# A change to a kernel

A Trainium2 kernel in Tile. Each change is traced through the code before it is run; then its result is given, and at the end why.

## The inputs

From the reference program:

~~~python
kernel_name = 'mk_gps_d1_gnn_r8_d510b8'
~~~

The reference program's inputs, by name, type and shape:

~~~text
x: float32 [2500, 512]
src: int32 [42500]
dst: int32 [42500]
edge_type_8: int32 [42500]
L0_gnn_W_self: float32 [512, 512]
L0_gnn_b_self: float32 [512]
L0_gnn_W_rel: float32 [16, 512, 512]
L0_gnn_b_rel: float32 [16, 512]
L0_mix_qkv_w: float32 [1536, 512]
L0_mix_qkv_b: float32 [1536]
L0_mix_out_w: float32 [512, 512]
L0_mix_out_b: float32 [512]
L0_mix_ln_gamma: float32 [512]
L0_mix_ln_beta: float32 [512]
L0_ffn_Ins_tk: float32 [1, 16, 512]
L0_ffn_gate_w: float32 [512, 8]
L0_ffn_expert_w: float32 [8, 512, 512]
L0_ffn_expert_b: float32 [8, 512]
L0_ffn_gamma_w: float32 [8, 512]
L0_ffn_beta_w: float32 [8, 512, 512]
L0_ffn_rmod_w: float32 [512, 8]
~~~

## The kernel

This version passes the check below. Parts that the changes do not touch are left out, as marked.

~~~python
from contextlib import ExitStack, nullcontext
import concourse.bass as bass
import concourse.tile as tile
from concourse import mybir
from concourse.masks import make_identity, make_upper_triangular
from concourse._compat import with_exitstack
F32 = mybir.dt.float32
F32R = mybir.dt.float32r
F16 = mybir.dt.float16
I32 = mybir.dt.int32
AF = mybir.ActivationFunctionType
ALU = mybir.AluOpType
AX = mybir.AxisListType
ENG = mybir.EngineType
PSUM = bass.MemoryType.PSUM
DRAM = bass.MemoryType.DRAM
P = 128
N = 2500
D = 512
DC = D // P
NT = (N + P - 1) // P
NP = NT * P
LAST = N - (NT - 1) * P
G = 4
NG = NT // G
E2 = 42500
EP, EC = 125, 340
R = 8
HEADS = 8
NEX = 8
NI = 16
B = 32
NB = (N + B - 1) // B
Q = 5
CAP = Q * P
BT = P // B
NCH = NB * Q
NCOL = 400
# ... lines 39 to 50 stand in the diff
EPS_NORM = 1e-8
@with_exitstack
def gps_layer(ctx: ExitStack, tc: tile.TileContext, a: dict, out: bass.AP):
    nc = tc.nc
    ctx.enter_context(tc.manual_schedule(engines={ENG.PE, ENG.DVE, ENG.Activation, ENG.SP}))
    const = ctx.enter_context(tc.tile_pool(name="const", bufs=1))
    dram = ctx.enter_context(tc.tile_pool(name="dram", bufs=1, space=DRAM))
    table = [dram.tile([R * N, D], F32, name=f"table{h}") for h in range(2)]
    ent = [dram.tile([P * NCOL, 2], I32, name="ent0"), dram.tile([E2 + CAP, 2], I32, name="ent1")]
    raw0 = dram.tile([E2, 2], I32, name="raw0")
    acc_d = dram.tile([NP, D], F32, name="acc_d")
    base_d = dram.tile([NP, D], F32, name="base_d")
    bias_d = dram.tile([NEX, D], F32, name="bias_d")
    ident = const.tile([P, P], F32, name="ident")
    make_identity(nc, ident)
    eps_ln = const.tile([P, 1], F32, name="eps_ln")
    nc.gpsimd.memset(eps_ln, EPS_LN)
    ones = const.tile([P, P], F32, name="ones")
    nc.gpsimd.memset(ones, 1.0)
# ... lines 70 to 75 stand in the diff
    lng = const.tile([P, DC], F32, name="lng")
    lnb = const.tile([P, DC], F32, name="lnb")
    gam_b = const.tile([P, NEX], F32, name="gam_b")
    rgam_b = const.tile([P, NEX], F32, name="rgam_b")
    mv_all = const.tile([P, NT, 2], F32, name="mv_all")
    rstd_all = const.tile([P, NT], F32, name="rstd_all")
    rstd1 = const.tile([P, NT], F32, name="rstd1")
    murstd = const.tile([P, NT], F32, name="murstd")
    iota_h = const.tile([P, B], F32, name="iota_h")
    flag = const.tile([1, 1], I32, name="flag")
    es_x = ExitStack()
    es_m = ExitStack()
    more = es_m.enter_context(tc.tile_pool(name="more", bufs=1, side="right"))
    xn_pool = es_x.enter_context(tc.tile_pool(name="xnT", bufs=1, side="right"))
    lists = [(const, xn_pool)[h].tile([P, (NCOL, NCH)[h], 2], I32, name=f"list{h}")
             for h in range(2)]
    loc = [(const, xn_pool)[h].tile([P, NCH], F32, name=f"loc{h}") for h in range(2)]
    seg = ctx.enter_context(tc.tile_pool(name="seg", bufs=1))
    seg2 = ctx.enter_context(tc.tile_pool(name="seg2", bufs=2))
    seg_ps = ctx.enter_context(tc.tile_pool(name="seg_ps", bufs=2, space=PSUM))
    msgs = [(seg if i < 4 else more).tile([P, 2, D], F32, name=f"msg{i}")
            for i in range(4 + MORE)]
    def constants():
        nc.gpsimd.iota(lane_id, pattern=[[0, 1]], base=0, channel_multiplier=1,
# ... lines 100 to 105 stand in the diff
            nc.gpsimd.iota(t, pattern=[[B, NB], [0, Q]], base=0, channel_multiplier=0,
                           allow_small_or_imprecise_dtypes=True)
        nc.sync.dma_start(gate, a["gate"])
        nc.sync.dma_start(lng, a["ln_g"])
# ... lines 110 to 112 left out
    def tile_of(v, j):
        return v[j * P:(j + 1) * P, :]
# ... lines 115 to 120 left out
    def load_x(t, j):
        if rows_of(j) < P:
            nc.gpsimd.memset(t, 0.0)
        nc.sync.dma_start(t[:rows_of(j), :], a["x"][j * P:j * P + rows_of(j), :])
    def high(hi, x):
# ... lines 126 to 134 stand in the diff
        for c in range(DC):
            nc.tensor.matmul(ps, ll(c), rh(c), start=False, stop=stop and c == DC - 1,
                             skip_group_check=not stop)
    def together(i, group, reason):
# ... lines 139 to 146 stand in the diff
        ends.clear()
        for f in todo:
            g = f()
            if callable(g):
                ends.append(g)
        if end is not None:
            ends.append(end)
        for it in beside[:]:
            if next(it, END) is END:
                beside.remove(it)
        if now["placing"] is not None:
            now["room"] += us / PLACE[now["half"] is not None]
            while now["room"] >= 1.0:
                now["room"] -= 1.0
                if next(now["placing"], END) is END:
# ... lines 162 to 168 stand in the diff
                next(summing, END)
    def drain():
        while beside or ends:
            tick(0.0)
    def wait(n):
        for _ in range(n):
            yield
    def sort_messages(sp, sp2, pp):
        src = xn_pool.tile([EP, EC], I32, name="src")
        dst = sp.tile([EP, EC], I32, name="dst")
        nxt = sp.tile([EP, EC], I32, name="nxt")
        rel = sp.tile([EP, EC], I32, name="rel")
# ... lines 181 to 183 left out
        nc.gpsimd.iota(halves, pattern=[[1, NB + 1]], base=0, channel_multiplier=0,
                       allow_small_or_imprecise_dtypes=True)
# ... lines 186 to 195 left out
        yield from wait(3)
        down = sp.tile([EP, EC], F32, name="down")
        t = down.bitcast(I32)
# ... lines 199 to 227 left out
        base = sp.tile([EP, NB], F32, name="base")
        nc.vector.tensor_copy(base, pre)
        entries = []
        for h, (to, of) in enumerate(((src, dst), (dst, src))):
# ... lines 232 to 245 left out
        def windows():
# ... lines 247 to 273 left out
            yield from wait(2)
# ... lines 275 to 281 left out
        tails = iter(range(NB + 1))
        pos, pos_i, lane, place, over = down, nxt, rel, src, dst.bitcast(F32)
        nc.vector.memset(rank, -1.0)
        half = EC // 2
        one = ones[:EP, 0:1].to_broadcast([EP, half])
        for cols, n in ((slice(0, half), 3), (slice(half, EC), 2)):
            rk = rank[:, cols]
            for b0 in range(0, NB, n):
                bs = range(b0, min(b0 + n, NB))
                hots, ats = [], []
                for b in bs:
                    hots.append(sp2.tile([EP, half], F16, name="hot", bufs=4))
                    nc.vector.tensor_single_scalar(hots[-1], buckets[0][:, cols], float(b),
                                                   op=ALU.is_equal)
                for b, hot in zip(bs, hots):
                    ats.append(sp2.tile([EP, half], F16, name="at", bufs=4))
# ... lines 298 to 337 left out
    def hot_of(h, t):
        nb = min(BT, NB - t * BT)
        hot = seg2.tile([P, BT * Q, B], F32, name="hot")
        wide = [P, nb * Q, B]
        at = loc[h][:, t * BT * Q:t * BT * Q + nb * Q]
# ... lines 343 to 346 left out
    def gather(h, t, q):
# ... lines 348 to 358 left out
    def sums(h, begin, done):
# ... lines 360 to 370 left out
        for t in range(NT):
            nb = min(BT, NB - t * BT)
            ps = seg_ps.tile([P, D], F32, name="sum")
            more = begin(t, ps)
            for q in range(Q):
                ahead()
                msg = took.pop(0)
                for c in range(nb):
                    nc.tensor.matmul(ps[c * B:(c + 1) * B, :], hot[:, c * Q + q, :],
                                     msg[c // 2][:, c % 2, :],
                                     start=(q == 0 and more is None), stop=(q == Q - 1),
# ... lines 382 to 385 left out
                if q == Q - 1:
                    ends.append(lambda t=t, ps=ps, n=nb * B, more=more: done(t, ps, n, more))
                    hot = after
                yield
    own, looked = {}, set()
    def own_product(t, ps):
        s = slice(t * P, (t + 1) * P)
        product(ps, (lambda c: xh[:, c, s], lambda c: xl[:, c, s]),
                (lambda c: own["h"][:, c, :], lambda c: own["l"][:, c, :]), stop=False)
        return True
    def store_first(t, ps, rows, more):
        s = seg2.tile([P, D], F32, name="s")
        nc.vector.tensor_add(s, ps, own["b"])
        nc.sync.dma_start(tile_of(acc_d, t), s)
    def load_first(t, ps):
# ... lines 401 to 421 stand in the diff
        yield from sums(1, own_product, store_first)
        now["tails"] = True
        while now["half"] != 0:
            yield
        yield from sums(0, load_first, add_second)
        now["heads"] = True
    summing = all_sums()
    def sum_all(fl):
        with tc.If(fl > 0), tc.tile_pool(name="gen", bufs=1) as gp, \
                tc.tile_pool(name="gen_ps", bufs=2, space=PSUM) as pp:
            acc = gp.tile([P, NT, D], F32, name="acc")
            nc.sync.dma_start(acc, acc_d.rearrange("(t p) d -> p t d", p=P))
            with tc.For_i(0, EC, 1) as i:
                for h in range(2):
                    e = gp.tile([EP, 2], I32, name=f"e{h}")
# ... lines 437 to 444 left out
                    for t in range(NT):
                        hot = gp.tile([EP, P], F32, name=f"hot{h}", bufs=2)
                        nc.vector.tensor_scalar(hot, iota[:EP, :], float(t * P), to, op0=ALU.add,
                                                op1=ALU.is_equal)
                        ps = pp.tile([P, D], F32, name="gps")
                        nc.tensor.matmul(ps, hot, m, start=True, stop=True)
                        nc.vector.tensor_add(acc[:, t], acc[:, t], ps)
            nc.sync.dma_start(acc_d.rearrange("(t p) d -> p t d", p=P), acc)
    def ffn_constants():
        with tc.tile_pool(name="fc", bufs=1) as fp, \
                tc.tile_pool(name="fc_ps", bufs=1, space=PSUM) as pp:
# ... lines 456 to 467 left out
            yield from wait(3)
# ... lines 469 to 483 left out
            def fetch(k):
                h, c, d = k // 8, k % DC, slice(k // DC % 2 * 256, k // DC % 2 * 256 + 256)
                w = fp.tile([P, 4, 256], F32, name="beta", bufs=3)
                nc.sync.dma_start(
                    w, a["beta_w"][4 * h:4 * h + 4, :, c, d].rearrange("e p d -> p e d"))
                pieces.append((h, c, d, w))
# ... lines 490 to 513 left out
    def second_norm(g, tiles, mp, ps_of):
# ... lines 515 to 517 left out
        for jj in range(G):
            load_x(xs[jj], g * G + jj)
        yield from wait(2)
        for jj in range(G):
# ... lines 522 to 530 left out
        for jj in range(G):
# ... lines 532 to 537 left out
        last = None
        for c in range(DC + 1):
            if last is not None:
                low(*last)
            if c < DC:
# ... lines 543 to 550 left out
                last = zl[:, c, :], z, zh[:, c, :]
# ... lines 552 to 556 left out
    def query_weights():
        while not now["tails"]:
            yield
        yield from wait(2)
        nc.vector.tensor_single_scalar(rstd1, rstd_all, 1.0, op=ALU.add)
# ... lines 562 to 564 left out
        own["qh"] = wh = own["pool"].tile([P, DC, D], F32R, name="ownh")
        own["ql"] = wl = own["pool"].tile([P, DC, D], F32R, name="ownl")
        yield from split_weights(wh, wl, 0, own["stage"])
    def split_weights(wh, wl, i, stage):
# ... lines 569 to 571 left out
        yield from wait(2)
# ... lines 573 to 577 left out
    def transforms():
        with tc.tile_pool(name="rw", bufs=1, side="right") as rp, \
                tc.tile_pool(name="rh", bufs=3, side="right") as hp, \
                tc.tile_pool(name="rel_ps", bufs=3, space=PSUM) as pp:
            ready = {}
            def weights(k):
# ... lines 584 to 596 left out
                if k:
                    yield from wait(4)
# ... lines 599 to 606 left out
            def transform(k):
# ... lines 608 to 617 left out
                for j in range(NT):
# ... lines 619 to 621 left out
                    ps = pp.tile([P, D], F32, name="ps")
                    product(ps, (lambda c: xh[:, c, s], lambda c: xl[:, c, s]),
                            (lambda c: wh[:, c, :], lambda c: wl[:, c, :]))
                    def end(h=h, ps=ps, j=j):
                        if now["scan"]:
                            nc.scalar.copy(h[:, j % 2, :], ps)
                            nc.gpsimd.tensor_add(h[:, j % 2, :], h[:, j % 2, :], b)
                        else:
                            nc.vector.tensor_add(h[:, j % 2, :], ps, b)
                        if j % 2:
                            store(h, j // 2)
# ... lines 633 to 635 left out
            sorting = sort_messages(
                es_s.enter_context(tc.tile_pool(name="sort", bufs=1)),
                es_s.enter_context(tc.tile_pool(name="sort2", bufs=2)),
                es_s.enter_context(tc.tile_pool(name="sort_ps", bufs=1, space=PSUM)))
            with tc.tile_pool(name="ln", bufs=3) as lp, \
                    tc.tile_pool(name="ln_ps", bufs=2, space=PSUM) as lpp:
                xs, tps = {}, {}
# ... lines 643 to 659 left out
                        ps = tps[j] = lpp.tile([P, DC, P], F32, name="tps")
# ... lines 661 to 701 left out
            later = ffn_constants()
# ... lines 703 to 712 left out
            own["pool"] = es_w.enter_context(tc.tile_pool(name="own", bufs=1))
# ... lines 714 to 737 left out
                        lambda: zpp.tile([P, G * P], F32, name="ps"))
# ... lines 739 to 754 left out
    wp = es_q.enter_context(tc.tile_pool(name="mixw", bufs=1, side="right"))
# ... lines 756 to 760 left out
    EARLY = 3
    rec = {}
    ob = wp.tile([P, D], F32, name="ob")
    wo = {}
    def normalizers(part, mp, pp):
        groups = (range(EARLY), range(EARLY, NG))[part]
        ps = pp.tile([P, G * P], F32, name="ps")
# ... lines 768 to 774 left out
        hi, lo = rec[part] = [wp.tile([P, G * P], F32R, name=f"rec{2 * part + n}")
                              for n in range(2)]
        r = mp.tile([P, G * P], F32, name="kv1")
        nc.vector.tensor_single_scalar(r, ps, EPS_NORM, op=ALU.add)
# ... lines 779 to 784 left out
    def weighted(g, ps_of, n):
        hi, lo = rec[0 if g < EARLY else 1]
        for c in range(DC):
            ps = ps_of()
            s = slice(32 * c, 32 * c + 32)
            nc.tensor.matmul(ps, sel[s, g, :], hi[s, :], start=True, stop=False)
            nc.tensor.matmul(ps, sel[s, g, :], lo[s, :], start=False, stop=True)
            def end(c=c, ps=ps):
                if c == 0:
                    qh_of[g] = qh_t[:, g % 2]
                    ql_of[g] = queries_tile(F32R) if g else ql_t
                q, qh, ql = q_of[g][:, c, :], qh_of[g], ql_of[g]
                nc.vector.tensor_mul(q, q, ps)
                high(qh[:, c, :], q)
                return lambda: low(ql[:, c, :], q, qh[:, c, :])
            ends.append(end)
            if c % n == n - 1:
                yield
    def queries_keys_values():
        with tc.tile_pool(name="qkvw", bufs=1) as kw, tc.tile_pool(name="mix2", bufs=2) as mp, \
                tc.tile_pool(name="mix_ps", bufs=4, space=PSUM) as pp, \
                tc.tile_pool(name="kv_ps", bufs=1, space=PSUM) as kp:
            nc.sync.dma_start(ob, a["out_b"].partition_broadcast(P))
            bq = kw.tile([P, DC], F32, name="bq")
            nc.sync.dma_start(bq, a["q_b"])
            b_of = [None]
            for i in (1, 2):
                t = kw.tile([P, D], F32, name=f"b{i}")
                nc.sync.dma_start(t, a["qkv_b"][i * D:(i + 1) * D].partition_broadcast(P))
                b_of.append(t)
            bq1 = kw.tile([P, DC], F32, name="bq1")
            nc.vector.tensor_single_scalar(bq1, bq, 1.0, op=ALU.add)
            bqn = kw.tile([P, DC], F32, name="bqn")
            nc.vector.tensor_single_scalar(bqn, bq, -1.0, op=ALU.mult)
# ... lines 819 to 826 stand in the diff
            nc.vector.tensor_copy(sel.rearrange("k g (i p) -> k (g i) p", i=2),
                                  row[:, :2 * NG].unsqueeze(2).to_broadcast([P, 2 * NG, 64]))
            kvps = kp.tile([P, DC, P], F32, name="kvps")
            ksps = kp.tile([P, DC], F32, name="ksps")
            beside.append(split_weights(*w_of[1], 1, lambda: [
                mp.tile([P, D], F32, name=f"kv{1 + c % 2}") for c in range(DC)]))
            beside.append(split_weights(*w_of[2], 2, lambda: [
                wp.tile([P, D], F32, name=f"rec{c}") for c in range(DC)]))
            def update(j, k, v):
                rows = rows_of(j)
                for c in range(DC):
                    cs = slice(c * P, (c + 1) * P)
                    flags = dict(start=(j == 0 and c == 0), stop=(j == NT - 1 and c == DC - 1),
# ... lines 840 to 846 stand in the diff
                    lambda: pp.tile([P, G * P], F32, name="ps")))
            def queries(g):
                zh, zl = z_of[g]
                wh, wl = w_of[0]
                q_of[g] = queries_tile(F32)
                for c in range(DC):
                    ps = pp.tile([P, G * P], F32, name="ps")
                    cs = slice(c * P, (c + 1) * P)
                    product(ps, (lambda cc: wh[:, cc, cs], lambda cc: wl[:, cc, cs]),
                            (lambda cc: zh[:, cc, :], lambda cc: zl[:, cc, :]))
                    def end(ps=ps, c=c, g=g):
                        to = q_of[g][:, c, :]
                        ex = mp.tile([P, G * P], F32, name="ex")
                        nc.scalar.activation(ex, ps, AF.Relu, bias=bqn[:, c:c + 1], scale=-1.0)
                        nc.scalar.activation(to, ps, AF.Identity, bias=bq1[:, c:c + 1])
                        nc.scalar.activation(ex, ex, AF.Exp, scale=-1.0)
                        return lambda: nc.vector.tensor_tensor(to, to, ex, op=ALU.max)
                    tick(2.6, end)
            def keys_values(g):
                zh, zl = z_of[g]
                for jj in range(G):
                    s = slice(jj * P, (jj + 1) * P)
                    kv = []
                    for i in (1, 2):
                        ps = pp.tile([P, D], F32, name="ps")
                        wh, wl = w_of[i]
                        product(ps, (lambda cc: zh[:, cc, s], lambda cc: zl[:, cc, s]),
                                (lambda cc: wh[:, cc, :], lambda cc: wl[:, cc, :]))
                        t = mp.tile([P, D], F32, name=f"kv{i}")
                        kv.append(t)
                        def end(ps=ps, i=i, t=t):
                            nc.vector.tensor_add(t, ps, b_of[i])
                            if i == 1:
                                ex = mp.tile([P, D], F32, name="ex")
                                nc.scalar.activation(ex, t, AF.Relu, scale=-1.0)
# ... lines 882 to 895 stand in the diff
                    t = mp.tile([P, D], F32, name="xt", bufs=G)
# ... lines 897 to 903 stand in the diff
                        s = slice(64 * i, 64 * i + 64)
                        nc.vector.tensor_copy(ksd[s, c, 30 + i:31 + i], ksps[s, c:c + 1])
                        nc.vector.tensor_copy(kvb[s, c, s], kvps[s, c, s])
                yield
                both = normalizers(0, mp, pp)
                wo["h"] = woh = wp.tile([P, DC, D], F32R, name="w1h")
                wo["l"] = wol = wp.tile([P, DC, D], F32R, name="w1l")
                for c in range(DC):
                    ps = pp.tile([P, D], F32, name="ps")
                    nc.tensor.matmul(ps, kvb[:, c, :], w[c], start=True, stop=True)
                    def end(ps=ps, c=c):
                        high(woh[:, c, :], ps)
                        low(wol[:, c, :], ps, woh[:, c, :])
                    ends.append(end)
                    if c % 2:
# ... lines 919 to 924 stand in the diff
            norm(2)
            queries(1)
            keys_values(1)
# ... lines 928 to 932 left out
            beside.append(finish())
            queries(3)
            queries(4)
            tick(1.0)
# ... lines 937 to 951 stand in the diff
    top_hit = rt.tile([P, NT, 2, NEX], F32, name="top_hit", bufs=1)
    top_row = rt.tile([P, NT, 2], I32, name="top_row", bufs=1)
    node = rt.tile([P, NT], F32, name="node", bufs=1)
    valid = rt.tile([P, 1], F32, name="valid", bufs=1)
    biases = rt.tile([P, D], F32R, name="biases", bufs=1)
    cnt = rt.tile([P, NEX], F32, name="cnt", bufs=1)
    for t0, t1 in BATCHES:
        nc.gpsimd.iota(node[:, t0:t1], pattern=[[P, t1 - t0]], base=0,
# ... lines 960 to 965 stand in the diff
    WIDE = 2 * max(t1 - t0 for t0, t1 in BATCHES)
    def small(name, w=NEX, dt=F32):
        return rt.tile([P, w], dt, name=name, bufs=1)
    def look(t, x):
        mv = rt.tile([P, 2], F32, name="mv")
        rstd = rt.tile([P, 2], F32, name="rstd")
        stats(rt, x, mv)
        std(rstd[:, 0:1], mv[:, 1:2])
        yield
        z = rt.tile([P, D], F32, name="z")
        normalize(z, x, mv, rstd)
        yield
        ps = rt_ps.tile([P, DC, P], F32, name="tps", bufs=2)
# ... lines 979 to 981 left out
        fT = rt.tile([P, DC, P], F32, name="fT", bufs=1)
        nc.scalar.copy(fT, ps)
        yield
        for c in range(DC):
            nc.tensor.matmul(logits[:, t * NEX:(t + 1) * NEX], fT[:, c, :], gate[:, c, :],
                             start=(c == 0), stop=(c == DC - 1))
        looked.add(t)
    def normalize(z, x, mv, rstd):
        nc.vector.reciprocal(rstd[:, 0:1], rstd[:, 0:1])
        nc.vector.scalar_tensor_tensor(rstd[:, 1:2], mv[:, 0:1], -1.0, rstd[:, 0:1],
                                       op0=ALU.mult, op1=ALU.mult)
        nc.scalar.activation(z, x, AF.Identity, bias=rstd[:, 1:2], scale=rstd[:, 0:1])
    def router():
        for g in range(NG):
            ts = range(g * G, g * G + G)
            i = batch_of(ts[0])
            group = [P, G, NEX]
# ... lines 999 to 1003 left out
            def many(name, n=1, dt=F32):
                return rt.tile([P, n, G, NEX], dt, name=name, bufs=1)
# ... lines 1006 to 1018 left out
            for n in range(2):
                w, hit = top_w[:, ts[0]:ts[0] + G, n], chosen[:, n]
                nc.vector.tensor_reduce(w, prob, AX.X, ALU.max)
                nc.vector.tensor_tensor(hit, prob, over(w), op=ALU.is_equal)
                nc.vector.tensor_mul(hit, hit, rev.unsqueeze(1).to_broadcast(group))
                nc.vector.tensor_reduce(top, hit, AX.X, ALU.max)
                nc.vector.tensor_tensor(hit, hit, over(top), op=ALU.is_equal)
                if n == 0:
                    nc.vector.scalar_tensor_tensor(prob, hit, -2.0, prob, op0=ALU.mult,
                                                   op1=ALU.add)
            both = many("both")[:, 0]
            nc.vector.tensor_add(both, chosen[:, 0], chosen[:, 1])
            if g == NG - 1:
                nc.vector.tensor_mul(both[:, G - 1], both[:, G - 1],
                                     valid.to_broadcast([P, NEX]))
            yield
            k = NT * NEX + g % 2 * 2 * G * NEX
            cps = logits[:, k:k + 2 * G * NEX].rearrange("p (o t e) -> p o t e", o=2, e=NEX)
# ... lines 1037 to 1045 left out
            nc.vector.tensor_mul(pick, chosen, place.unsqueeze(1).to_broadcast([P, 2, G, NEX]))
            at = top_at[:, ts[0]:ts[0] + G, :].rearrange("p t n -> p n t")
            nc.vector.tensor_reduce(at, pick, AX.X, ALU.add)
            if ts[-1] + 1 == BATCHES[i][1]:
                yield from plan(i)
    shares = {}
    def shares_of(g):
        ts = slice(g * G, g * G + G)
        both = rt.tile([P, G, 2, NEX], F32, name="pick", bufs=1)
        nc.vector.tensor_mul(both, top_hit[:, ts],
                             top_w[:, ts].unsqueeze(3).to_broadcast([P, G, 2, NEX]))
        nc.vector.tensor_add(both[:, :, 0], both[:, :, 0], both[:, :, 1])
        share = rt.tile([P, G, 4, NEX], F32R, name="share", bufs=1)
        for n in (0, 1, 3):
            high(share[:, :, n, :], both[:, :, 0])
        low(share[:, :, 2, :], both[:, :, 0], share[:, :, 0, :])
        yield
        ps = rt_ps.tile([P, DC, P], F32, name="tps", bufs=2)[:, 0, :]
        nc.tensor.transpose(ps, share.bitcast(F32).rearrange("p t n e -> p (t n e)"), ident)
        yield
        shares[g] = rt.tile([P, P], F32R, name="shares", bufs=3)
# ... lines 1067 to 1074 stand in the diff
        nc.vector.tensor_single_scalar(ni, cnt, float(P - 1), op=ALU.add)
        nc.vector.tensor_single_scalar(ni, ni, 7, op=ALU.arith_shift_right)
        nc.vector.tensor_copy(n, ni)
        end = small("end")
        nc.vector.tensor_tensor_scan(end, ones[:, :NEX], n, 0.0, op0=ALU.mult, op1=ALU.add)
        ex = small("ex", 1)
        ge = small("ge")
        nc.vector.tensor_scalar(ge, end, lane_id, None, op0=ALU.is_le)
        nc.vector.tensor_reduce(ex, ge, AX.X, ALU.add)
        nc.vector.tensor_single_scalar(ex, ex, float(NEX - 1), op=ALU.min)
        nc.vector.tensor_sub(end, end, n)
        nc.vector.tensor_single_scalar(end, end, float(P), op=ALU.mult)
        w = 2 * (t1 - t0)
# ... lines 1088 to 1094 stand in the diff
        nc.vector.tensor_copy(to, row)
        yield
# ... lines 1097 to 1105 stand in the diff
        if t1 == NT:
            miss = small("miss", 1)
            nc.vector.tensor_scalar(miss, valid, -float(P), float(P), op0=ALU.mult, op1=ALU.add)
            nc.vector.tensor_scalar(col[:, w - 2:], col[:, w - 2:], miss, None, op0=ALU.add)
        yield
# ... lines 1111 to 1117 stand in the diff
            if part is not None:
                nc.vector.tensor_add(its, its, part)
                part = None
            if hots:
                part = logits[:, k + x0 % 2 * 64:k + x0 % 2 * 64 + nq]
                for x, (left, right) in enumerate(hots):
                    nc.tensor.matmul(part, left, right[:, :nq], start=(x == 0),
# ... lines 1125 to 1134 stand in the diff
            yield
        if part is not None:
            nc.vector.tensor_add(its, its, part)
        who = rt.tile([P, 64], I32, name="who")
        nc.vector.tensor_copy(who[:, :nq], its)
        plans[i] = table_i, who
        yield from shares_of(t0 // G)
# ... lines 1142 to 1167 stand in the diff
                qh, ql = qh_of.pop(g), ql_of.pop(g)
                for jj in range(G):
                    j = g * G + jj
                    s = slice(jj * P, (jj + 1) * P)
# ... lines 1172 to 1204 stand in the diff
    ewh, ewl = [None] * DC, [None] * DC
# ... lines 1206 to 1225 stand in the diff
        nc.vector.tensor_scalar(x, x, is_low, None, op0=ALU.mult)
        nc.vector.tensor_single_scalar(is_low, is_low, 1.0, op=ALU.is_lt)
        nc.vector.scalar_tensor_tensor(biases, hi.bitcast(F32), is_low, x, op0=ALU.mult,
# ... lines 1229 to 1235 stand in the diff
                ewl[c] = ew_pool.tile([P, NEX, D], F32R, name="e")
            for e in range(NEX):
# ... lines 1238 to 1251 stand in the diff
        nc.gpsimd.indirect_dma_start(
            out=x, out_offset=None, in_=xx_d[i][:, :],
            in_offset=bass.IndirectOffsetOnAxis(ap=plans[i][1][:, q:q + 1], axis=0))
        yield from wait(2)
        mv = fp.tile([P, 2], F32, name="mv")
        rstd = fp.tile([P, 2], F32, name="rstd")
        stats(fp, x, mv)
# ... lines 1259 to 1262 left out
        ps = pp.tile([P, DC, P], F32, name="tps", bufs=1)
# ... lines 1264 to 1266 left out
        zh = fp.tile([P, DC, P], F32R, name="zh")
        zl = fp.tile([P, DC, P], F32R, name="zl")
# ... lines 1269 to 1273 left out
    def finish(i):
        def fetch(j):
            rows = rows_of(j)
            x = rt.tile([P, D], F32, name="u", bufs=UB)
            nc.sync.dma_start(x, tile_of(xx_d[i], j - BATCHES[i][0]))
            y = msgs[j % len(msgs)]
            for n in range(2):
# ... lines 1281 to 1291 stand in the diff
        for j in range(t0, t1):
            if j % G == 0:
                later = shares_of(j // G + 1) if j + G < t1 else iter(())
            next(later, None)
            rows = rows_of(j)
            x, y, ps = got.pop(j)
            nc.vector.tensor_add(x, x, ps)
            for n in range(2):
                nc.vector.scalar_tensor_tensor(x[:rows], y[:rows, n, :], top_w[:rows, j, n:n + 1],
                                               x[:rows], op0=ALU.mult, op1=ALU.add)
            nc.sync.dma_start(out[j * P:j * P + rows, :], x[:rows, :])
            if j + 2 < t1:
                got[j + 2] = fetch(j + 2)
            yield
    splits = expert_splits()
    beside.append(splits)
    todo = [(i, q) for i in range(len(BATCHES)) for q in range(chunks[i])]
    started = 0
    for k, (i, q) in enumerate(todo):
        while True:
            if (started < min(k + LEAD + 1, len(todo)) and todo[started][0] in plans
                    and splits not in beside):
                beside.append(feed(*todo[started]))
# ... lines 1315 to 1317 left out
            tick(WAIT)
        zh, zl = fed.pop((i, q))
        e = nc.tensor.value_load(plans[i][0][0:1, q:q + 1], min_val=0, max_val=NEX - 1)
        ps = pp.tile([P, D], F32, name="ps")
        product(ps, (lambda c: zh[:, c, :], lambda c: zl[:, c, :]),
                (lambda c: ewh[c][:, bass.ds(e, 1), :].rearrange("p o d -> p (o d)"),
                 lambda c: ewl[c][:, bass.ds(e, 1), :].rearrange("p o d -> p (o d)")))
        def end(ps=ps, i=i, q=q):
            y = fp.tile([P, D], F32, name="y")
            nc.scalar.copy(y, ps)
            nc.sync.dma_start(ys[i][q * P:(q + 1) * P, :], y)
            if q == chunks[i] - 1:
                beside.append(finish(i))
        tick(3.1, end)
    tick(0.0)
    drain()
def kernel(**inputs):
    import numpy as np
    import concourse.bacc as bacc
    from concourse.bass_utils import run_bass_kernel_spmd
# ... lines 1338 to 1379 left out
~~~

## The check

Each version is built for the chip and then run in the instruction-level simulator with its race detector on. The run must end, and the outputs must be finite and agree with the reference within bounds. A version can fail by a data race, a semaphore race, a deadlock, NaN or inf, wrong values, a read of memory that it has not written, or a refusal by the build. The simulator fills memory that was never written with NaN and refuses most reads of bytes that still belong to an earlier tile. Tile gives a tile its slot at its first write; tiles of one tag take their slots in the order in which the code first writes them, while other ready work may be reordered; a deadlock over slots is found when the kernel is built.

## Change 1, to the kernel above

~~~diff
--- before.py
+++ after.py
@@ -39,12 +39,13 @@
 FAR = 1 << 20
 OUTSIDE = 1 << 20
 BATCHES = ((0, 12), (12, NT))
-STEP = (2.7, 3.35, 4.0)
+STEP = (2.7, 3.35, 5.0, 3.0)
 UB = 5
 AHEAD = 6
 PLACE = (1.04, 5.2)
-SPLITS = 1
-WAIT = 0.7
+SPLITS = 4
+WAIT = 1.0
+LOADS = 2
 MORE = 2
 SPLIT = 48
 EPS_LN = 1e-5
@@ -70,6 +71,7 @@
     before = const.tile([P, P], F32, name="before")
     make_upper_triangular(nc, before, val=1.0, diag=False)
     iota = const.tile([P, P], F32, name="iota")
+    iota16 = const.tile([P, P], F16, name="iota16")
     lane_id = const.tile([P, 1], F32, name="lane_id")
     rev = const.tile([P, NEX], F32, name="rev")
     gate = const.tile([P, DC, NEX], F32, name="gate")
@@ -100,6 +102,8 @@
                        allow_small_or_imprecise_dtypes=True)
         nc.gpsimd.iota(iota, pattern=[[1, P]], base=0, channel_multiplier=0,
                        allow_small_or_imprecise_dtypes=True)
+        nc.gpsimd.iota(iota16, pattern=[[1, P]], base=0, channel_multiplier=0,
+                       allow_small_or_imprecise_dtypes=True)
         nc.gpsimd.iota(rev, pattern=[[-1, NEX]], base=NEX, channel_multiplier=0,
                        allow_small_or_imprecise_dtypes=True)
         for t in loc:
@@ -126,9 +130,11 @@
         nc.scalar.copy(hi, x)
     def low(lo, x, hi):
         nc.vector.tensor_sub(lo, x, hi.bitcast(F32))
-    def product(ps, lhs, rhs, stop=True):
+    def product(ps, lhs, rhs, stop=True, between=None):
         (lh, ll), (rh, rl) = lhs, rhs
         for c in range(DC):
+            if between is not None and c == DC - 1:
+                between()
             nc.tensor.matmul(ps, lh(c), rh(c), start=(c == 0), stop=False,
                              skip_group_check=not stop)
             nc.tensor.matmul(ps, lh(c), rl(c), start=False, stop=False, skip_group_check=not stop)
@@ -139,8 +145,8 @@
         tc.declare_no_dep(i.ins, group=group, reason=reason)
         tc.add_to_no_dep_group(group, i.ins)
     ends, beside = [], []
-    now = {"half": None, "tails": False, "heads": False, "scan": True, "summed": 0, "based": 0,
-           "placing": None, "ffn": False, "gather": None, "room": 0.0, "credit": 0.0}
+    now = {"half": None, "tails": False, "heads": False, "scan": True, "based": 0,
+           "placing": None, "step": 0, "gather": None, "room": 0.0, "credit": 0.0}
     END = object()
     def tick(us, end=None):
         todo = ends[:]
@@ -162,7 +168,7 @@
                     now["placing"] = None
                     break
         if now["half"] is not None:
-            step = STEP[2 if now["ffn"] else now["half"]]
+            step = STEP[now["half"] or now["step"]]
             now["credit"] += us
             while now["credit"] >= step:
                 now["credit"] -= step
@@ -401,21 +407,38 @@
         s = seg2.tile([P, D], F32, name="s")
         nc.sync.dma_start(s, tile_of(acc_d, t))
         own[t] = s
+    early, stored, late = set(), set(), set()
     def add_second(t, ps, rows, more):
         s = own.pop(t)
         nc.vector.tensor_add(s[:rows], s[:rows], ps[:rows])
-        now["summed"] = t + 1
-        if t >= now["based"]:
-            nc.sync.dma_start(tile_of(acc_d, t), s)
-            return
-        u = rt.tile([P, D], F32, name="u", bufs=UB)
-        nc.sync.dma_start(u, tile_of(base_d, t))
-        return lambda: meet(t, s, u)
+        (late if t in late else early).add(t)
+        def fetch():
+            if t in late:
+                if now["based"] <= t:
+                    return fetch
+                u = rt.tile([P, D], F32, name="u", bufs=UB)
+                nc.sync.dma_start(u, tile_of(base_d, t))
+                return lambda: meet(t, s, u)
+            if "row" not in own:
+                return fetch
+            u = own["row"]()
+            load_x(u, t)
+            return lambda: store_second(t, s, u)
+        return fetch()
+    def residual(t, u):
+        nc.vector.scalar_tensor_tensor(u, u, rstd1[:, t:t + 1], ob, op0=ALU.mult, op1=ALU.add)
+    def store_second(t, s, u):
+        residual(t, u)
+        nc.vector.scalar_tensor_tensor(u, s, 0.0, u, op0=ALU.max, op1=ALU.add)
+        nc.sync.dma_start(tile_of(acc_d, t), u)
+        stored.add(t)
     def batch_of(t):
         return [t < t1 for _, t1 in BATCHES].index(True)
     def meet(t, s, u):
+        nc.vector.scalar_tensor_tensor(u, s, 0.0, u, op0=ALU.max, op1=ALU.add)
+        complete(t, u)
+    def complete(t, u):
         i = batch_of(t)
-        nc.vector.scalar_tensor_tensor(u, s, 0.0, u, op0=ALU.max, op1=ALU.add)
         nc.sync.dma_start(tile_of(xx_d[i], t - BATCHES[i][0]), u)
         beside.append(look(t, u))
     def all_sums():
@@ -819,8 +842,6 @@
             w_of = [(own["qh"], own["ql"])]
             for i, pool in ((1, wp), (2, kw)):
                 w_of.append([pool.tile([P, DC, D], F32R, name=f"w{i}{n}") for n in "hl"])
-            kvb = kw.tile([P, DC, P], F32, name="kvb")
-            nc.vector.memset(kvb, 0.0)
             nc.vector.memset(ksd, 0.0)
             row = kw.tile([P, 32], F32, name="row")
             nc.vector.tensor_reduce(row, ident.rearrange("k (c r) -> k r c", c=DC), AX.X, ALU.add)
@@ -840,7 +861,7 @@
                                  skip_group_check=True)
                     nc.tensor.matmul(kvps[:, c, :], v[:rows, cs], k[:rows, cs], **flags)
                     nc.tensor.matmul(ksps[:, c:c + 1], k[:rows, cs], ones[:rows, 0:1], **flags)
-            late = []
+            last = []
             def norm(g):
                 beside.append(second_norm(
                     g, lambda: [mp.tile([P, D], F32, name="xt", bufs=G) for _ in range(G)], mp,
@@ -882,14 +903,14 @@
                                 nc.scalar.activation(ex, ex, AF.Exp, scale=-1.0)
                                 return lambda: nc.vector.scalar_tensor_tensor(
                                     t, t, 1.0, ex, op0=ALU.add, op1=ALU.max)
-                        if i == 2 and late:
-                            update(*late.pop())
+                        if i == 2 and last:
+                            update(*last.pop())
                             tick(3.6, end)
                         else:
                             tick(2.6, end)
                         if g == 2 and jj == 2 and i == 1:
                             norm(4)
-                    late.append((g * G + jj, *kv))
+                    last.append((g * G + jj, *kv))
             def finish():
                 w = []
                 for c in range(DC):
@@ -897,7 +918,9 @@
                     nc.sync.dma_start(t, a["out_w"][:, c])
                     w.append(t)
                 yield
-                update(*late.pop())
+                update(*last.pop())
+                kvb = mp.tile([P, DC, P], F32, name="kv2")
+                nc.vector.memset(kvb, 0.0)
                 yield
                 for c in range(DC):
                     for i in range(2):
@@ -919,6 +942,7 @@
                         next(both)
                         yield
                 yield from both
+            own["row"] = lambda: mp.tile([P, D], F32, name="u", bufs=1)
             norm(1)
             queries(0)
             keys_values(0)
@@ -937,15 +961,17 @@
             tick(1.0)
             for _ in normalizers(1, mp, pp):
                 tick(1.0)
+            del own["row"]
+            tick(0.0)
     queries_keys_values()
     es_w.close()
     chunks = [(2 * (min(t1 * P, N) - t0 * P) + NEX * (P - 1)) // P for t0, t1 in BATCHES]
     xx_d = [dram.tile([(t1 - t0) * P, D], F32, name=f"xx{i}") for i, (t0, t1) in enumerate(BATCHES)]
     ys = [dram.tile([c * P, D], F32, name=f"ys{i}") for i, c in enumerate(chunks)]
     ew_pool = ctx.enter_context(tc.tile_pool(name="ew", bufs=DC))
+    ql_t = ew_pool.tile([P, DC, G * P], F32R, name="e")
     qh_t = ew_pool.tile([P, 2, DC, G * P], F32R, name="e")
-    ql_t = ew_pool.tile([P, DC, G * P], F32R, name="e")
-    acc_t = ew_pool.tile([P, 2 * DC, D], F32, name="e")
+    ew = []
     rt = ctx.enter_context(tc.tile_pool(name="route", bufs=2))
     top_w = rt.tile([P, NT, 2], F32, name="top_w", bufs=1)
     top_at = rt.tile([P, NT, 2], F32, name="top_at", bufs=1)
@@ -960,6 +986,7 @@
                        channel_multiplier=1, allow_small_or_imprecise_dtypes=True)
     nc.gpsimd.memset(valid, 0.0)
     nc.gpsimd.memset(valid[:LAST], 1.0)
+    own["row"] = lambda: rt.tile([P, D], F32, name="u", bufs=UB)
     rt_ps = ctx.enter_context(tc.tile_pool(name="route_ps", bufs=1, space=PSUM))
     logits = rt_ps.tile([P, 512], F32, name="logits")
     plans = {}
@@ -1067,8 +1094,6 @@
         nc.scalar.copy(shares[g], ps)
         yield
     def plan(i):
-        while not now["ffn"]:
-            yield
         t0, t1 = BATCHES[i]
         n = small("n")
         ni = small("ni", NEX, I32)
@@ -1088,7 +1113,7 @@
         hits = top_hit[:, t0:t1].rearrange("p t n e -> p (t n) e")
         first = rt.tile([P, D], F32, name="z")[:, :w * NEX].rearrange("p (t e) -> p t e", e=NEX)
         nc.vector.tensor_mul(first, hits, end.unsqueeze(1).to_broadcast([P, w, NEX]))
-        row = fp.tile([P, WIDE], F32, name="row", bufs=1)[:, :w]
+        row = rt.tile([P, WIDE], F32, name="row", bufs=1)[:, :w]
         nc.vector.tensor_reduce(row, first, AX.X, ALU.add)
         nc.vector.tensor_add(row, row, top_at[:, t0:t1].rearrange("p t n -> p (t n)"))
         to = top_row[:, t0:t1].rearrange("p t n -> p (t n)")
@@ -1097,9 +1122,9 @@
         k = NT * NEX + 4 * G * NEX
         tps = logits[0:1, k + 64:k + 128]
         nc.tensor.matmul(tps, ex, ident[:, :64], start=True, stop=True)
-        lane_i = fp.tile([P, WIDE], I32, name="lane_i", bufs=1)[:, :w]
-        lane = fp.tile([P, WIDE], F32, name="lane", bufs=1)[:, :w]
-        col = fp.tile([P, WIDE], F32, name="col", bufs=1)[:, :w]
+        lane_i = rt.tile([P, WIDE], I32, name="lane_i", bufs=1)[:, :w]
+        lane = rt.tile([P, WIDE], F32, name="lane", bufs=1)[:, :w]
+        col = rt.tile([P, WIDE], F32, name="col", bufs=1)[:, :w]
         for x, op, v in ((lane, ALU.bitwise_and, P - 1), (col, ALU.arith_shift_right, 7)):
             nc.vector.tensor_single_scalar(lane_i, to, v, op=op)
             nc.vector.tensor_copy(x, lane_i)
@@ -1111,7 +1136,7 @@
         table_i = rt.tile([1, 64], I32, name="plan")
         nc.vector.tensor_copy(table_i, tps)
         nq = chunks[i]
-        its = fp.tile([P, 64], F32, name="its", bufs=1)[:, :nq]
+        its = rt.tile([P, 64], F32, name="its", bufs=1)[:, :nq]
         nc.vector.memset(its, 0.0)
         hots, part = [], None
         for x0 in range(0, w + 6, 3):
@@ -1125,10 +1150,10 @@
                                      stop=(x == len(hots) - 1))
                 hots = []
             for x in range(x0, min(x0 + 3, w)):
-                left = fp.tile([P, P], F16, name="left", bufs=6)
-                nc.vector.tensor_scalar(left, iota, lane[:, x:x + 1], None, op0=ALU.is_equal)
-                right = fp.tile([P, 64], F16, name="right", bufs=6)
-                nc.vector.tensor_scalar(right[:, :nq], iota[:, :nq], col[:, x:x + 1],
+                left = rt.tile([P, P], F16, name="left", bufs=5)
+                nc.vector.tensor_scalar(left, iota16, lane[:, x:x + 1], None, op0=ALU.is_equal)
+                right = rt.tile([P, 64], F16, name="right", bufs=5)
+                nc.vector.tensor_scalar(right[:, :nq], iota16[:, :nq], col[:, x:x + 1],
                                         node[:, t0 + x // 2:t0 + x // 2 + 1],
                                         op0=ALU.is_equal, op1=ALU.mult)
                 hots.append((left, right))
@@ -1142,26 +1167,44 @@
         yield
     def expert_loads():
         for c in range(DC - 1):
+            while c == 2 and not based:
+                yield
+            ew.append(ew_pool.tile([P, NEX, D], F32, name="e"))
             for e in range(0, NEX, 2):
-                nc.scalar.dma_start(ew[c][:, e:e + 2], a["expert_w"][e:e + 2, :, c].rearrange("e p d -> p e d"))
-                yield from wait(2)
+                nc.scalar.dma_start(
+                    ew[c][:, e:e + 2],
+                    a["expert_w"][e:e + 2, :, c].rearrange("e p d -> p e d"))
+                yield from wait(LOADS)
+    based = set()
     def projection():
         with tc.tile_pool(name="mixo_ps", bufs=2, space=PSUM) as pp:
             for _ in weighted(0, lambda: pp.tile([P, G * P], F32, name="proj"), 2):
                 tick(0.9)
             def others():
                 for g in range(1, NG):
-                    yield from weighted(
-                        g, lambda: pp.tile([P, G * P], F32, name="wide", bufs=1), 1)
+                    for _ in weighted(
+                            g, lambda: pp.tile([P, G * P], F32, name="wide", bufs=1), 1):
+                        yield from wait(2)
             beside.append(others())
             us = {}
             def fetch(j):
+                while j in early and j not in stored:
+                    tick(0.0)
                 us[j] = rt.tile([P, D], F32, name="u", bufs=UB)
-                load_x(us[j], j)
+                if j in early:
+                    nc.sync.dma_start(us[j], tile_of(acc_d, j))
+                else:
+                    late.add(j)
+                    load_x(us[j], j)
             fetch(0)
             tick(0.0)
             tick(0.0)
+            now["step"] = 2
             for g in range(NG):
+                if g == 0:
+                    beside.append(expert_loads())
+                if g == 2:
+                    based.add(0)
                 if g == NG - 1:
                     del msgs[4:]
                     free[:] = [m for m in free if m in msgs]
@@ -1172,33 +1215,25 @@
                     u = us.pop(j)
                     if j + 1 < NT:
                         fetch(j + 1)
-                    nc.vector.scalar_tensor_tensor(u, u, rstd1[:, j:j + 1], ob, op0=ALU.mult,
-                                                   op1=ALU.add)
-                    acc = None
-                    if j < now["summed"]:
-                        acc = acc_t[:, j % (2 * DC)]
-                        nc.sync.dma_start(acc, tile_of(acc_d, j))
+                    if j in late:
+                        residual(j, u)
                     ps = pp.tile([P, D], F32, name="proj")
                     product(ps, (lambda cc: qh[:, cc, s], lambda cc: ql[:, cc, s]),
-                            (lambda cc: wo["h"][:, cc, :], lambda cc: wo["l"][:, cc, :]))
-                    def end(ps=ps, j=j, u=u, acc=acc):
+                            (lambda cc: wo["h"][:, cc, :], lambda cc: wo["l"][:, cc, :]),
+                            between=lambda: tick(1.9))
+                    def end(ps=ps, j=j, u=u):
                         nc.vector.scalar_tensor_tensor(u, ps, murstd[:, j:j + 1], u,
                                                        op0=ALU.subtract, op1=ALU.add)
                         now["based"] = j + 1
-                        if acc is None and j >= now["summed"]:
+                        if j in late:
                             nc.sync.dma_start(tile_of(base_d, j), u)
-                            return
-                        if acc is None:
-                            acc = acc_t[:, j % (2 * DC)]
-                            nc.sync.dma_start(acc, tile_of(acc_d, j))
-                        return lambda: meet(j, acc, u)
-                    tick(2.6, end)
+                        else:
+                            complete(j, u)
+                    tick(0.7, end)
             tick(0.0)
             tick(0.0)
     beside.append(router())
     projection()
-    ew = [ew_pool.tile([P, NEX, D], F32, name="e") for c in range(DC - 1)]
-    beside.append(expert_loads())
     es_q.close()
     es_m.close()
     ewh_pool = ctx.enter_context(tc.tile_pool(name="ewh", bufs=1, side="right"))
@@ -1206,20 +1241,19 @@
     for c in range(2):
         ewh[c], ewl[c] = [ewh_pool.tile([P, NEX, D], F32R, name=f"e{c}{n}") for n in "hl"]
     fp = ctx.enter_context(tc.tile_pool(name="ffn", bufs=2))
-    now["ffn"] = True
+    now["step"] = 3
     pp = ctx.enter_context(tc.tile_pool(name="ffn_ps", bufs=2, space=PSUM))
     def expert_biases():
-        x = fp.tile([P, D], F32, name="x", bufs=4)
-        for k in range(4):
-            for n in range(4):
-                nc.scalar.dma_start(x[32 * k + 8 * n:32 * k + 8 * n + 8, :], bias_d[:, :])
+        x = fp.tile([P, D], F32, name="y")
+        nc.sync.dma_start(x, bias_d.rearrange("e d -> (e d)").partition_broadcast(P // NEX)
+                          .rearrange("k (e d) -> k e d", e=NEX))
         is_low = small("is_low", 1)
         at = small("lane_at", 1, I32)
         nc.vector.tensor_copy(at, lane_id)
         nc.vector.tensor_single_scalar(at, at, 24, op=ALU.bitwise_and)
         nc.vector.tensor_single_scalar(is_low, at, 8.0, op=ALU.is_equal)
         yield from wait(2)
-        hi = fp.tile([P, D], F32R, name="x", bufs=4)
+        hi = fp.tile([P, D], F32R, name="y")
         high(hi, x)
         yield
         low(x, x, hi)
@@ -1229,7 +1263,13 @@
                                        op1=ALU.add)
         yield
     def expert_splits():
-        yield from expert_biases()
+        last = []
+        def fetch(e):
+            last.append(fp.tile([P, D], F32, name="xy"[e % 6 // 4], bufs=(4, 2)[e % 6 // 4]))
+            nc.sync.dma_start(last[e], a["expert_w"][e, :, DC - 1])
+        for e in range(6):
+            fetch(e)
+        yield
         for c in range(DC):
             if c >= 2:
                 ewh[c] = ew_pool.tile([P, NEX, D], F32R, name="e")
@@ -1238,14 +1278,16 @@
                 if c < DC - 1:
                     w = ew[c][:, e]
                 else:
-                    w = fp.tile([P, D], F32, name="x", bufs=4)
-                    nc.scalar.dma_start(w, a["expert_w"][e, :, c])
+                    w = last[e]
                 nc.scalar.activation(ewh[c][:, e], w, AF.Copy, scale=gam_b[:, e:e + 1])
                 nc.vector.scalar_tensor_tensor(ewl[c][:, e], w, gam_b[:, e:e + 1],
                                                ewh[c][:, e].bitcast(F32), op0=ALU.mult,
                                                op1=ALU.subtract)
+                if c == DC - 1 and e < 2:
+                    fetch(e + 6)
                 if e % SPLITS == SPLITS - 1:
                     yield
+        yield from expert_biases()
     fed = {}
     def feed(i, q):
         x = fp.tile([P, D], F32, name="x", bufs=4)
@@ -1281,11 +1323,13 @@
                 nc.gpsimd.indirect_dma_start(
                     out=y[:rows, n, :], out_offset=None, in_=ys[i][:, :],
                     in_offset=bass.IndirectOffsetOnAxis(ap=top_row[:rows, j, n:n + 1], axis=0))
-            ps = rt_ps.tile([P, DC, P], F32, name="tps", bufs=2).rearrange("p c q -> p (c q)")
+            ps = seg_ps.tile([P, D], F32, name="sum")
             k = 32 * (j % G)
             nc.tensor.matmul(ps, shares[j // G][k:k + 24, :], biases[k:k + 24, :], start=True,
                              stop=True)
             return x, y, ps
+        while not now["heads"]:
+            yield
         t0, t1 = BATCHES[i]
         got = {t0: fetch(t0), t0 + 1: fetch(t0 + 1)}
         yield
~~~

### Trace

1. Inventory, in diff order.
- Constants: `STEP` gains a fourth entry, `SPLITS = 4`, `WAIT = 1.0`, `LOADS = 2`. `iota16` is 128 F16 columns in `const`, filled by `nc.gpsimd.iota`.
- `product` gains `between`. `now` loses "summed" and "ffn" and gains "step".
- `add_second`, `residual`, `store_second` and `complete`: early head sums join x and `ob` in `acc_d`; late ones still pass through `base_d`.
- `kvb` moves from `kw` to `mp` tag "kv2"; `late` becomes `last`; `own["row"]` is `mp` "u", bufs=1, later `rt` "u".
- Tag "e": `acc_t` is gone, `ql_t` and `qh_t` swap, and `ew` fills during projection.
- `plan` loses its wait and uses `rt`; left/right have bufs=5.
- `projection`: `wait(2)` in `others`, a mid-product tick, new fetch rules.
- Biases and splits use tags "x" and "y"; `finish` uses `seg_ps` "sum".

2. Tag "e", four slots. First writes run `qh_t` (`high`), `ql_t` (`low`), ew0, ew1, ew2, ewh[2], ewl[2], ewh[3], ewl[3]. Can ew2 block the Activation queue? It is held by `while c == 2 and not based`, and `based.add(0)` runs at g == 2. `ql_t` belongs to g=0 only (`queries_tile(F32R) if g else ql_t`), whose last product precedes that. A slot is free without any later instruction. ewh[2] takes the slot of `qh_t` after projection; ewl[2] and ewh[3] follow the c=0 and c=1 splits, ewl[3] follows c=2. No cycle.

3. Are the `ew` pieces all loaded, in code order, before `expert_splits` reads them? Twelve pieces at two ticks each make 24. Projection makes 20 × 2 = 40 ticks. Pieces of c=0 and 1 take 16, about when g == 2 begins, and c=2 ends near tick 25. Written before read.

4. `others` against the products. Two `tick(0.0)` calls precede the loop, then each tile gives two ticks. For g=1, matmuls c=0..3 go out at ticks 1, 3, 5, 7; the last `high` is at 8 and its `low` at 9. Loop entry to g=1 comes after tick 10. For g=2 the last `low` is at 17, entry after 18; for g=4, 33 against 34. The operands are written first.

5. The opposite direction: `qh_t[:, g % 2]` gives g=2 the half of g=0. The first `high` of g=2 is at tick 10. Tile j=3 has ticks 9 (inside `product`) and 10 (after it), so the overwrite is issued after the last read. Can `while j in early and j not in stored: tick(0.0)` shift this? `add_second` loads u in one tick and stores in the next, so a collision costs one extra tick. Shifted by one, g=2 writes c=0 during j=3's `between`, when only c=3 is unread. Two extra ticks before one boundary would corrupt values. Head sums take 5 × 5.0 us per tile against 2.6 us for projection, so projection catches up and later tiles are `late`. One collision is plausible; two are unlikely.

6. `between` and PSUM. The tick inside `product` runs `end(j-1)`, which reads the other "proj" slot of two. Other groups write their own PSUM tiles, so the open accumulation is not cleared. `end` binds j, ps and u by default arguments.

7. `add_second` deferral. `fetch` returns itself while "row" is absent or `now["based"] <= t`, and `tick` re-queues any callable. During it, `s` (seg2) is held. Could the SP queue stall on a third `s` ahead of the load that frees the first? After "row" exists, fetch and store take two ticks while sums are 13.5 us apart. The start of half 0 relative to `queries_keys_values` stands in left-out lines, so two sums pending at its start cannot be excluded from the print. With `mp` "u" bufs=1 two pending fetches would stall SP; this remains open but is not shown.

8. The gap where "row" is deleted: `del own["row"]` then `tick(0.0)` runs any waiting `store_second` inside the `mp` scope. No tick follows until the `rt` version exists. A sum finishing in that tick waits in `ends` and loads at the next one.

9. Data of early tiles: `s` was read from `acc_d`, then `store_second` writes `x*rstd1 + ob + max(s, 0)` there; `fetch(j)` reads only when `j in stored`. The projection then adds `ps - murstd` and calls `complete`. Late tiles get `residual` before `end`, go to `base_d`, and `meet` adds the relu. Both sums equal the earlier formula. Membership is exclusive: `late.add(j)` only if not in `early`, and `add_second` consults `late`. Each tile completes once.

10. "u" with five slots: us[j], us[j+1], one in `look` for two ticks, one for meet or store. At most about five, and looks advance twice per tile now. No stall is found.

11. `kvb` as "kv2": 4 × 128 × 4 = 2048 bytes, same as [P, D]. `update(*last.pop())` precedes it and later code takes no other "kv2". The memset precedes the block copies.

12. `plan` early: `rt`, `logits`, `node` and `valid` exist before `router` is queued. `iota16` holds 0..127 exactly in F16; an F32 pointer scalar beside an F16 stream is allowed, as the Trainium skill's VectorE page says a [P, 1] operand is read at its own dtype. Left tiles: three live per step plus two spare; matmuls of the previous three precede the next writes.

13. Splits: e=0..3 in "x", 4 and 5 in "y", 6 and 7 reuse the slots of last[0] and last[1] after their reads. Biases then take two "y" slots; `feed` starts only when `splits not in beside`.

14. The bias DMA: source [16, 8, 512], destination [128, 512], equal 65536 elements, row 8k+e holding expert e as before. Whether the builder accepts differing ranks is not printed.

15. `finish`: two "sum" tiles live, each read before the next fetch; `while not now["heads"]` keeps it off the sums' slots and off `msgs`.

16. Space: the pool total cannot be formed; additions are a few KiB against `kvb` and the `fp` tiles removed.

17. Forecast: the riskiest new access is the `qh_t` half reuse under added ticks, closed by the two-tick pacing in `yield from wait(2)` and the one-tick limit of step 5. Slot deadlock at the start of the head sums comes next. No fault follows from the printed lines, so a pass is expected.

Verdict before the run: it passes the check (chance of passing: 70 in 100).

### Result

The version deadlocked.

~~~text
DeadlockException: Deadlock detected!
Tile sum_17793 (needed by I-17794, InstMatmult from kernel.py::1328) is waiting for a slot of tag 'sum' (without tag= or offset=, a tile's tag is its name) of pool 'seg_ps' (bufs=2); all of that tag's slots are held by sum_17746, sum_17761.
Tile share_17776 (needed by I-17777, InstTensorCopy from kernel.py::130) is waiting for a slot of tag 'share' (without tag= or offset=, a tile's tag is its name) of pool 'route' (bufs=1); all of that tag's slots are held by share_17768.
Tile x_17918 (needed by I-17921, InstDMACopy from kernel.py::1294) is waiting for a slot of tag 'x' (without tag= or offset=, a tile's tag is its name) of pool 'ffn' (bufs=4); all of that tag's slots are held by x_17813, x_17835, x_17859, x_17886.
If the tiles on a line above must be live at the same time, raise bufs= for their tag or give some of them another tag.
  line 1421, in kernel: with tile.TileContext(nc) as tc:
~~~

## Trying a fix

The message names three waits. `share_17776` (bufs=1) waits in `high` for `share_17768`. The matmul I-17794 waits for a third "sum". `x_17918` is a feed held up behind them. The ids between `share_17768` and `share_17776` leave room only for the first tile's `high` and `low` calls and the second's products, so two `shares_of` calls started back to back: likely `plan(1)`'s, then `finish(0)`'s. The first tile's transpose comes only after a `yield`, behind I-17794 on the PE. I-17794 needs a "sum" slot freed by `finish`'s `tensor_add`, which the Vector queue holds behind the second `low`. That closes the cycle. The change moved the product to "sum"; here `finish(0)` overlaps `plan(1)`. The transpose must be issued before another generator can write "share"; removing the `yield` needs no bytes, unlike a second buffer.

~~~diff
--- before.py
+++ after.py
@@ -1087,5 +1087,4 @@
             high(share[:, :, n, :], both[:, :, 0])
         low(share[:, :, 2, :], both[:, :, 0], share[:, :, 0, :])
-        yield
         ps = rt_ps.tile([P, DC, P], F32, name="tps", bufs=2)[:, 0, :]
         nc.tensor.transpose(ps, share.bitcast(F32).rearrange("p t n e -> p (t n e)"), ident)
~~~

Every use of a "share" tile now precedes the next one's first write in code order, so the PE reaches the transpose before I-17794. Two calls in one tick fill both "tps" slots, which is enough because the looks are over by `plan(1)` and `finish` no longer uses that tag. `plan(0)` may meet a look there one tick earlier. Space is unchanged. Later "sum" waits and the `qh_t` reuse of step 5 remain the untested risks. Chance of passing: 69 in 100.

The patched version passed the check.

The run confirms that issuing the transpose right after `low` breaks the cycle; it was not run on a chip. For the check the patch cures the fault. It gives up the one-step pause in which other work could go ahead of the transpose. "must be issued before another generator can write" is too strong: `bufs=2` on "share" is another place, untested. "the looks are over by `plan(1)`" guesses at left-out lines of `router`.

## Why change 1 failed

The deciding rule comes from the code and the message: scheduled engines keep code order, and a tile's slot is freed only after its last access, here its last reader. A single-slot tile whose last reader is issued after a `yield` is therefore at risk when another generator writes that tag in between: it locks if anything ahead of that reader in its queue waits, through any chain, on the second write. The kernel before the change had the same slot, the same callers and no lock; likely only timing kept the callers apart.

On a chip. The build stops while the instructions are being ordered, so no program exists and nothing reaches a chip.

The trace in hindsight. No step visited `share = rt.tile([P, G, 4, NEX], F32R, name="share", bufs=1)`. Step 12 followed `plan` but stopped before its tail `yield from shares_of(t0 // G)`.

Step 15 began with "two "sum" tiles live, each read before the next fetch". That is the issue order. It was not checked whether the reading `tensor_add` could be blocked on DVE, where `next(later, None)` issues a share's `low` just ahead of it.

The overlap could be suspected from the print: `finish(0)` is queued only at the end of batch 0's last chunk and starts only once `now["heads"]` is set, and the last looks and `plan(1)` likely follow the head sums too. Batch 0 starts a `later` at j = 0 and j = 4, and nothing printed excluded the plan's own `shares_of`. Step 17's "No fault follows from the printed lines" was therefore too strong and its forecast of a pass was false, and the slot deadlock that it ranked second was placed at the start of the head sums, not after their end.

Step 10's "At most about five" was an estimate, not a count. Step 7 left a possible stall on `mp` "u" open; the message does not name it, and the patched version keeps that code and passes.

To carry over. When a change lets one generator run beside another, check every tag both of them write that has fewer buffers than the tiles they may hold at once. Follow each queue from the write that finds no slot to the instruction that frees one, including the matmuls standing ahead of it.
